# A change to a kernel

A Trainium2 kernel in raw Bass. Each change is traced through the code before it is run; then its result is given, and at the end why.

## The inputs

From the reference program:

~~~python
kernel_name = 'mk_early_fusion_embed_d2_tok_img768_r4_c01d93'
~~~

The reference program's inputs, by name, type and shape:

~~~text
x: float32 [16, 3, 112, 112]
x_txt: int32 [16, 77]
mask_BS_i1_0: int32 [16, 77]
L0_tok_W: float32 [192, 3840]
L0_tok_b: float32 [192]
L0_tok_gamma: float32 [192]
L0_tok_beta: float32 [192]
L0_txt_word_emb: float32 [30522, 192]
L0_txt_pos_emb: float32 [128, 192]
L0_txt_type_emb: float32 [2, 192]
L0_txt_ln_gamma: float32 [192]
L0_txt_ln_beta: float32 [192]
L0_attn_proj: float32 [64, 16]
L0_attn_ln1_g: float32 [192]
L0_attn_ln1_b: float32 [192]
L0_attn_ln2_g: float32 [192]
L0_attn_ln2_b: float32 [192]
L0_attn_W1: float32 [192, 768]
L0_attn_b1: float32 [768]
L0_attn_W2: float32 [768, 192]
L0_attn_b2: float32 [192]
L0_ffn_enc_w: float32 [192, 64]
L0_ffn_enc_b: float32 [64]
L0_ffn_sw_w: float32 [64, 8]
L0_ffn_sw_b: float32 [8]
L0_ffn_w1: float32 [8, 192, 64]
L0_ffn_b1: float32 [8, 64]
L0_ffn_w2: float32 [8, 64, 192]
L0_ffn_b2: float32 [8, 192]
L1_attn_W_q: float32 [192, 192]
L1_attn_W_k: float32 [192, 192]
L1_attn_W_v: float32 [192, 192]
L1_attn_W_o: float32 [192, 192]
L1_ffn_frac: float32 [2, 256]
L1_ffn_Wq: float32 [192, 192]
L1_ffn_bq: float32 [192]
L1_ffn_Wk: float32 [192, 192]
L1_ffn_bk: float32 [192]
L1_ffn_Wv: float32 [192, 192]
L1_ffn_bv: float32 [192]
L1_ffn_Wo: float32 [192, 192]
L1_ffn_bo: float32 [192]
L1_ffn_gamma: float32 []
L1_ffn_ln1_g: float32 [192]
L1_ffn_ln1_b: float32 [192]
L1_ffn_ln2_g: float32 [192]
L1_ffn_ln2_b: float32 [192]
L1_ffn_Wg: float32 [4, 192]
L1_ffn_bg: float32 [4]
L1_ffn_W1: float32 [4, 192, 768]
L1_ffn_b1: float32 [4, 768]
L1_ffn_W2: float32 [4, 768, 192]
L1_ffn_b2: float32 [4, 192]
~~~

## The kernel

This version passes the check below. Parts that the changes do not touch are left out, as marked.

~~~python
from contextlib import ExitStack
import concourse.bass as bass
from concourse import mybir
F32 = mybir.dt.float32
BF16 = mybir.dt.bfloat16
I32 = mybir.dt.int32
ALU = mybir.AluOpType
ACT = mybir.ActivationFunctionType
AX = mybir.AxisListType
B = 16
TI = 49
TT = 77
T = TI + TT
D = 192
KC = 96
# ... lines 16 to 27 left out
F = 768
FC = F // 128
HK = 64
NH = D // HK
FP = FC // 2
G = 4
GT = G * T
NG = B // G
# ... lines 36 to 38 left out
E1 = 4
# ... lines 40 to 42 left out
TB = D - TA
# ... lines 44 to 47 left out
def program(nc, p1, tokw, tok_b, ids, types, word_emb, type_emb, rows_in, text_in, eps_in, vecs, favor_in, f_w1, f_b1, f_w2,
            enc_w, sw_w, x_w1, x_b1, x_w2, x_b2, a_w, g_w, gate_w, gate_bias, m_w1, m_b1, m_w2, m_b2, gamma,
            rope, ident_in, centre_in, same_in, causal_in, expand_in, iota_in, out):
    with ExitStack() as ctx:
# ... lines 52 to 55 left out
        bank = ctx.enter_context(nc.psum_tensor("bank", [128, 8, 512], F32))
# ... lines 57 to 74 left out
        xhid = fbuf[:, 0:C0 * GT].rearrange("p (f t) -> p f t", f=C0)
        xsn = fbuf[0:T, C0 * GT:C0 * GT + G * D].rearrange("p (t d) -> p t d", t=G)
# ... lines 77 to 82 left out
        w_f1 = sb("w_f1", [128, NH, FP, 128])
        w_fb1 = sb("w_fb1", [128, FC])
        w_f2 = sb("w_f2", [128, FC, D])
# ... lines 86 to 93 left out
        w_gate = sb("w_gate", [128, NH, E1])
        gate_b = sb("gate_b", [T, E1])
        w_mb1 = sb("w_mb1", [128, E1, FC])
        w_mb2 = sb("w_mb2", [E1, D])
        w_m1 = sb("w_m1", [128, E1, NH, FP, 128])
        w_m2 = sb("w_m2", [128, E1, FC, D])
# ... lines 100 to 111 left out
        hid = work[:, 0:FC * GT].rearrange("p (f t) -> p f t", f=FC)
        acc = work[0:T, FC * GT:FC * GT + G * D].rearrange("p (t d) -> p t d", t=G)
        twice = work[0:T, FC * GT + G * D:FC * GT + 3 * G * D].rearrange("p (t c r d) -> p t c r d", t=G, c=NH, r=2)
        xt3 = sb("xt3", [128, NH, GT])
        pairs = fbuf[0:T, 0:2 * G * D].rearrange("p (t c r d) -> p t c r d", t=G, c=NH, r=2)
# ... lines 117 to 163 left out
        enct = sb("enct", [R0 + 1, GT])
# ... lines 165 to 171 left out
        oht = sb("oht", [E0, GT])
        ohtb = sb("ohtb", [E0, GT], BF16)
# ... lines 174 to 176 left out
        def S(name):
            if name not in sems:
                sems[name] = sem(name)
            return sems[name]
        early = [(ident[:], ident_in[0]), (w_f[:], favor_in), (rowtab[:], rows_in), (typerows[:], type_emb.partition_broadcast(T)),
                 (types_sb[:], types), (tokb[:], tok_b), (textrow[:], text_in), (epsrow[:], eps_in)]
        weights = [(w_f1[:], f_w1), (w_fb1[:], f_b1),
                   (w_f2[:], f_w2), (w_enc[:], enc_w), (w_sw[:], sw_w), (w_x1[:], x_w1), (w_xb1[:], x_b1),
                   (w_x2[:], x_w2), (w_xb2[:], x_b2), (iota8[:], iota_in), (w_a[:], a_w), (ropes[:], rope),
                   (centre[:], centre_in), (same[:], same_in), (w_g[:], g_w), (gamma_sb[:], gamma.partition_broadcast(T)),
                   (w_gate[:], gate_w), (gate_b[:], gate_bias.partition_broadcast(T)), (w_mb1[:], m_b1), (w_mb2[:], m_b2)]
        late = [(w_m1[:], m_w1), (w_m2[:], m_w2)]
        NW = len(weights)
        block = ctx.enter_context(nc.Block())
        @block.sync
        def _(sp):
            sp.dma_start(ids_sb[:], ids).then_inc(S("ids_in"), 16)
            for u in range(PF // 2):
                cs = slice(2 * u, 2 * u + 2)
                sp.dma_start(tokw_sb[:, cs], tokw[:, cs]).then_inc(S(f"tok_in{u}"), 16)
                sp.dma_start(grids[:, 0, cs], p1[0, :, cs].rearrange("p c (n y x) -> p c n y x", n=G, y=8)).then_inc(S(f"tok_in{u}"), 16)
            sp.dma_start(grids[:, 1], p1[1].rearrange("p c (n y x) -> p c n y x", n=G, y=8)).then_inc(S("p1_in1"), 16)
            sp.dma_start(vec[:], vecs.partition_broadcast(T)).then_inc(S("vec_in"), 16)
            for k in range(2, NG):
                sp.wait_ge(S("tok_mm"), k - 1)
                sp.dma_start(grids[:, k % 2], p1[k].rearrange("p c (n y x) -> p c n y x", n=G, y=8)).then_inc(S("p1_in1" if k % 2 else "tok_in0"), 16)
                if k == 2:
                    for dst, src in weights:
                        sp.dma_start(dst, src).then_inc(S("weights_in"), 16)
            for dst, src in late:
                sp.dma_start(dst, src).then_inc(S("late_in"), 16)
            for b, n in ((0, G), (G, G), (2 * G, G), (3 * G, 2), (3 * G + 2, 2)):
                sp.wait_ge(S("final"), b + n)
                sp.dma_start(out[b:b + n].rearrange("b t d -> t b d"), stream[:, b:b + n, :]).then_inc(S("out_done"), 16)
            sp.wait_ge(S("out_done"), 16 * (NG + 1))
        def hidden_bank(k, c):
            return (6, 3 if k == NG - 1 else 7)[c % 2]
        def mask_bank(k, c):
# ... lines 215 to 220 stand in the diff
            return not isinstance(k, int) or 0 <= k < B
        @block.gpsimd
        def _(pool):
            nc.gpsimd.memset(ones[:], 1.0).then_inc(S("pool_const"), 1)
            nc.gpsimd.memset(feps[:], 1e-4).then_inc(S("pool_const"), 1)
            nc.gpsimd.memset(halves[:, 0, :], -0.5).then_inc(S("pool_const"), 1)
            nc.gpsimd.memset(halves[:, 1, :], 0.5).then_inc(S("pool_const"), 1)
            nc.gpsimd.memset(xpad[:], 0.0).then_inc(S("pool_const"), 1)
            pool.wait_ge(S("pool_const"), 5)
            nc.gpsimd.memset(xpad[:, :, :, ONE:ONE + 1], 1.0).then_inc(S("pool_const"), 1)
            nc.gpsimd.memset(qp[:, :, :, :, T:TQ], 1e-4).then_inc(S("pool_const"), 1)
            pool.wait_ge(S("ids_in"), 16)
            for b in range(B):
                pool.indirect_dma_start(stream[TI:T, b, :], None, word_emb, bass.IndirectOffsetOnAxis(ids_sb[:, b:b + 1], 0)).then_inc(S(f"words_in{b // G}"), 16)
            pool.dma_start(identb[:], ident_in[0]).then_inc(S("cast_in"), 16)
            pool.dma_start(causal[:], causal_in).then_inc(S("cast_in"), 16)
            pool.dma_start(expand[:], expand_in).then_inc(S("cast_in"), 16)
            pool.wait_ge(S("pool_const"), 7)
            rs = [0]
            def inverse_deviation(P, n, lo=0):
                rs[0] += 1
                pool.wait_ge(S("var_ready"), rs[0])
                nc.gpsimd.tensor_tensor(rstd[0:P, lo:lo + n], var[0:P, lo:lo + n], halves[0:P, 0, 0:n], ALU.pow).then_inc(S("rstd_ready"), 1)
            def attention_tokens(n, k):
                if n == "a":
                    if inside(k - G):
                        pool.wait_ge(S("a_xtmm"), k - G + 1)
                    dst = xs[:, k % G, :]
                else:
                    dst = x1[:, k, :]
                nc.gpsimd.tensor_scalar(dst, stream[:, k, :], mean[:, k:k + 1], rstd[:, k:k + 1],
                                        ALU.subtract, ALU.mult).then_inc(S(n + "_xs"), 1)
            def causal_slot(s):
                if inside(s + 5):
                    attention_tokens("a", s + 5)
                if inside(s):
                    probs = prt[:, s % 2].rearrange("p j (c t) -> p (j c) t", t=T)
# ... lines 258 to 357 left out
        def _(dve):
# ... lines 359 to 432 left out
            def finished_moments(x, k, eps, dst):
                rows, mean_, var_, msum_, mdif_ = (group(x[part], k % NG) for part in ("st", "mean", "var", "msum", "mdif"))
                nc.vector.tensor_tensor(msum_, rows[:, :, 1], rows[:, :, 4], ALU.add)
                nc.vector.tensor_tensor(mdif_, rows[:, :, 1], rows[:, :, 4], ALU.subtract)
                done(nc.vector.tensor_tensor(var_, rows[:, :, 2], rows[:, :, 5], ALU.add))
# ... lines 438 to 441 left out
            def text_sums(k):
                rows = slice(0, T)
                words = stream[rows, G * k:G * k + G, :]
                dve.wait_ge(S(f"words_in{k}"), 16 * G)
                done(nc.vector.tensor_tensor(words, words, rowtab[rows, 0, :].unsqueeze(1).to_broadcast([T, G, D]), ALU.add))
                for b in range(G * k, G * k + G):
                    ins = nc.vector.scalar_tensor_tensor(stream[rows, b, :], typerows[rows, 1, :], typef[rows, b:b + 1], stream[rows, b, :],
# ... lines 449 to 535 left out
            def doubled(shift, r, dst=twice):
                nc.vector.tensor_tensor(dst[:, :, :, r, :], xs[:].rearrange("p t (c d) -> p t c d", d=HK),
                                        vec[:, shift, :].rearrange("p (c d) -> p c d", d=HK).unsqueeze(1).to_broadcast([T, G, NH, HK]),
# ... lines 539 to 650 left out
            def take_routes(k):
                dve.wait_ge(S("x_oht"), k + 1)
                nc.vector.tensor_copy(oht[:], bank[0:E0, 0, 0:GT])
                nc.vector.tensor_copy(ohtb[:], bank[0:E0, 0, 0:GT]).then_inc(S("x_ohts"), 1)
            def masked(k, c):
                dve.wait_ge(S("x_hid"), C0 * k + c + 1)
                dve.wait_ge(S("x_mask"), C0 * k + c + 1)
                nc.vector.tensor_tensor(xhid[:, c, :], xhid[:, c, :], bank[:, mask_bank(k, c), 0:GT], ALU.mult).then_inc(S("x_masked"), 1)
# ... lines 659 to 793 left out
                    attended("g", s - 1)
                if inside(s + 1):
                    scaled_queries(s + 1)
                if inside(s + 3):
                    keys(s + 3)
                if inside(s + 2):
                    variances(s + 2)
                if inside(s - 2):
                    count_attended("g", s - 2)
            ready = []
            for s in range(FILL, B + 2 + LEAD):
                causal_slot(s)
                if s >= G + 1 and (s - 1) % G == 0 and inside(s - G - 1):
                    stats[0] += G
                    deviations(T, G, 1e-5, s - G - 1)
                q = s - LEAD
                standard_slot(q)
                if q in (5, 9, 13, 17):
                    stats[0] += G
                    ready.append(deviations(T, G, 1e-5, q - 5))
                if q == 9:
                    mixture_rows(0)
                if q in (10, 11):
                    mixture_pairs(0, q - 10)
            dve.wait_ge(S("g_sum"), B)
            def expert_sums(g, e, ts=range(G)):
                for t in ts:
                    dve.wait_ge(S("n_y"), 2 * NG + 16 * g + (4 * e + (t | 1) + 1))
                    if e == 2:
                        dve.wait_ge(S("m_bsum"), 4 * g + (t + 1))
                    elif e > 0:
                        dve.wait_ge(S("m_acc"), 16 * g + (4 * e + t - 3))
                    start = pairs[:, t, :, 0, :] if e == 0 else acc[:, t, :].rearrange("p (c d) -> p c d", d=HK)
                    y = bank[0:T, 4 + t // 2, t % 2 * D:(t % 2 + 1) * D]
                    nc.vector.scalar_tensor_tensor(acc[:, t, :].rearrange("p (c d) -> p c d", d=HK), y.rearrange("p (c d) -> p c d", d=HK),
                                                   pe_[:, t, E1 + e:E1 + e + 1], start, ALU.mult, ALU.add).then_inc(S("m_acc"), 1)
            def mixture_slot(g):
# ... lines 831 to 837 stand in the diff
                done(first_of(o1, p4, 2))
                done(nc.vector.scalar_tensor_tensor(lg[:, :, 0:E1], o1, -2.0, p4, ALU.mult, ALU.add))
                done(first_of(o2, lg[:, :, 0:E1], 2))
                done(nc.vector.tensor_tensor(o1, o1, o2, ALU.add))
                nc.vector.tensor_tensor(pe_[:, :, E1:2 * E1], o1, p4, ALU.mult).then_inc(S("m_comb"), 1)
                dve.wait_ge(S("m_comb"), g + 1)
                expert_sums(g, 0)
                dve.wait_ge(S("m_combt"), g + 1)
                nc.vector.tensor_copy(oht[0:E1, :], bank[0:E1, 0, 0:GT]).then_inc(S("m_combts"), 1)
                expert_sums(g, 1)
                for t in range(G):
                    dve.wait_ge(S("m_b"), g + 1)
                    dve.wait_ge(S("m_acc"), 16 * g + (4 + t + 1))
                    nc.vector.tensor_tensor(acc[:, t, :], acc[:, t, :], bank[0:T, t // 2, t % 2 * D:(t % 2 + 1) * D], ALU.add).then_inc(S("m_bsum"), 1)
                if g + 1 < NG:
                    mixture_rows(g + 1)
                    mixture_pairs(g + 1, 0)
                    mixture_pairs(g + 1, 1)
                expert_sums(g, 2)
                if g < NG - 1:
                    expert_sums(g, 3)
                    final_moments(g, range(G))
                    final_rows(g, range(G), g + 1)
                else:
                    for p in range(2):
                        expert_sums(g, 3, range(2 * p, 2 * p + 2))
                        final_moments(g, range(2 * p, 2 * p + 2))
                    for p in range(2):
                        final_rows(g, range(2 * p, 2 * p + 2), g + 1 + p)
                dve.wait_ge(S("final"), G * g + G)
            def final_moments(g, ts):
                dve.wait_ge(S("m_acc"), 16 * g + 12 + ts[-1] + 1)
                for t in ts:
                    ins = nc.vector.bn_stats(st[:, t, :], acc[:, t, :])
                done(ins)
                moments(T, len(ts), 1e-5, done, ts[0]).then_inc(S("m_var"), 1)
            def final_rows(g, ts, n):
# ... lines 875 to 884 left out
        def _(act):
# ... lines 886 to 890 left out
            def take_images(k):
# ... lines 892 to 894 left out
                nc.scalar.activation(tokt[:, 0:G * TI], bank[:, 5 if k == 1 else 4, 0:G * TI], ACT.Identity, bias=tokb[:, 0:1]).then_inc(S("tok_sb"), 1)
                nc.scalar.activation(tokt[:, G * TI:G * TI * 3 // 2], bank[:, 5 if k == 1 else 4, G * TI:G * TI * 3 // 2], ACT.Identity,
                                     bias=tokb[:, 1:2]).then_inc(S("tok_sb"), 1)
            def raw_norms(k):
                act.wait_ge(S("raw_ready"), k + 1)
                for b in range(G * k, G * k + G):
                    nc.scalar.activation(stream[:, b, :], stream[:, b, :], ACT.Identity, bias=raw["back"][:, b:b + 1],
                                         scale=raw["rstd"][:, b:b + 1]).then_inc(S("raw_norm"), 1)
            def first_norm(b):
                act.wait_ge(S("emb_ready"), b // G + 1)
                nc.scalar.activation(x1[:, b, :], stream[:, b, :], ACT.Identity, bias=emb["back"][:, b:b + 1],
                                     scale=emb["rstd"][:, b:b + 1]).then_inc(S("f_x1"), 1)
            def second_norm(k):
# ... lines 908 to 910 left out
                nc.scalar.activation(fx[:, k % 2, :], stream[:, k, :], ACT.Identity, bias=back2[:, k:k + 1],
                                     scale=scale2[:, k:k + 1]).then_inc(S("f_xs"), 1)
            def gelu_tokens(g, t):
                act.wait_ge(S("n_xtmm"), G * g + t + 1)
                nc.scalar.copy(xt3[:, :, t * T:(t + 1) * T], bank[:, t % 2 if g else 4, 0:NH * T].rearrange("p (c t) -> p c t", c=NH)).then_inc(S("n_xt"), 1)
            def gelu_pair(g, p):
                act.wait_ge(S("n_hmm"), FP * g + p + 1)
                for h in range(2):
                    f = 2 * p + h
                    nc.scalar.activation(hid[:, f, :], bank[:, 2 + h, 0:GT], ACT.Gelu, bias=w_fb1[:, f:f + 1]).then_inc(S("n_hid"), 1)
            def kernel_slot(s):
                if inside(s + 4):
                    second_norm(s + 4)
                if inside(s + 1):
# ... lines 925 to 927 left out
                    nc.scalar.activation(ek[:, (s + 1) % 2], ek[:, (s + 1) % 2], ACT.Identity, bias=feps[0:T, 0:1]).then_inc(S("f_ek"), 1)
# ... lines 929 to 957 left out
            def doubled_tokens(g, ts=range(G)):
                for t in ts:
                    act.wait_ge(S("n_xtmm"), B + G * g + t + 1)
                    nc.scalar.copy(xt3[:, :, t * T:(t + 1) * T], bank[:, mixture_bank(g, t), 0:NH * T].rearrange("p (c t) -> p c t", c=NH)).then_inc(S("n_xt"), 1)
            def route_tokens(k):
                act.wait_ge(S("x_xtmm"), k + 1)
                nc.scalar.copy(xtg[0:KC, :, :], bank[0:KC, 0:2, 0:GT]).then_inc(S("x_xt"), 1)
            def encoded(k):
                act.wait_ge(S("x_encmm"), k + 1)
                nc.scalar.copy(enct[0:R0, :], bank[0:R0, 0, 0:GT]).then_inc(S("x_enc"), 1)
# ... lines 968 to 970 left out
            def routed_hidden(k, c):
                act.wait_ge(S("x_hmm"), C0 * k + c + 1)
                nc.scalar.activation(xhid[:, c, :], bank[:, hidden_bank(k, c), 0:GT], ACT.Gelu, bias=w_xb1[:, c:c + 1]).then_inc(S("x_hid"), 1)
# ... lines 974 to 1021 left out
            def take_attended(n, k):
                act.wait_ge(S(n + "_otmm"), k + 1)
                nc.scalar.copy(ot[0:KC, 0, :, :], bank[0:KC, 6, 0:NK * T].rearrange("p (c t) -> p c t", c=NK)).then_inc(S(n + "_ot"), 1)
            def causal_slot(s):
                if inside(s + 2):
                    take_heads("a", s + 2)
                if inside(s + 3):
                    act.wait_ge(S("a_vmm"), s + 4)
                    nc.scalar.copy(vpad[:, (s + 3) % VB, :, 0:HD], bank[0:T, 4, 256:256 + D].rearrange("p (h d) -> p h d", d=HD)).then_inc(S("a_v"), 1)
                if inside(s + 4):
                    act.wait_ge(S("a_xtmm"), s + 5)
                    nc.scalar.copy(xt[0:KC, s % 2, :, :], bank[0:KC, 4, 0:NK * T].rearrange("p (c t) -> p c t", c=NK)).then_inc(S("a_xt"), 1)
                if inside(s - 1):
                    take_output("a", s - 1)
                if inside(s):
                    exponentials("a", s)
                if inside(s + 1):
                    take_shifted("a", s + 1)
                if inside(s - 1):
                    take_attended("a", s - 1)
            def standard_slot(s):
                if inside(s + 2):
                    take_heads("g", s + 2)
                if inside(s - 1):
                    take_output("g", s - 1)
                if inside(s + 4):
                    act.wait_ge(S("g_xtmm"), s + 5)
                    nc.scalar.copy(xtc[:, s % 2].rearrange("p a c t -> p (a c t)"), bank[0:KC + 1, 4, 0:2 * NK * T]).then_inc(S("g_xt"), 1)
                if inside(s):
                    exponentials("g", s)
                if inside(s - 1):
                    take_attended("g", s - 1)
                if inside(s + 3):
                    act.wait_ge(S("g_qvmm"), s + 4)
                    nc.scalar.copy(pads[:, s % 3, 0, :, 0:HD], bank[0:T, 4, 0:D].rearrange("p (h d) -> p h d", d=HD)).then_inc(S("g_qv"), 1)
                    nc.scalar.copy(vpad[:, (s + 4) % VB, :, 0:HD], bank[0:T, 4, D:2 * D].rearrange("p (h d) -> p h d", d=HD)).then_inc(S("g_qv"), 1)
                if inside(s + 1):
                    take_shifted("g", s + 1)
# ... lines 1060 to 1066 stand in the diff
                network_slot(s)
            for s in range(FILL, B + 2 + LEAD):
# ... lines 1069 to 1085 stand in the diff
            for g in range(NG):
                mixture_slot(g)
        @block.tensor
        def _(pe):
            mm = nc.tensor.matmul
            def image_product(k, w, grid, part, dy, dx, first, last):
                if part == 0:
                    return mm(bank[:, 5 if k == 1 else 4, 0:G * TI], w[:, 0:TA], grid[:, :, dy:dy + 7, dx:dx + 7], start=first, stop=last,
                              skip_group_check=True)
                for q in range(2):
                    ins = mm(bank[TB * q:TB * q + TB, 5 if k == 1 else 4, G * TI:G * TI * 3 // 2], w[:, TA:D],
                             grid[:, 2 * q:2 * q + 2, dy:dy + 7, dx:dx + 7], start=first, stop=last, skip_group_check=True)
                return ins
            def image_products(k, lo, hi):
                taps = ((1, 1), (1, 0), (0, 1), (0, 0))
                for n in range(lo, hi):
                    part, c, shift = n // (PF * SHIFTS), (n % (PF * SHIFTS)) // SHIFTS, n % SHIFTS
                    if n == 0:
                        if k > 1:
                            pe.wait_ge(S("tok_sb"), 2)
                        if k > 2:
                            pe.wait_ge(S("tok_in"), 2 * k)
                        pe.wait_ge(S("p1_in1" if k % 2 else "tok_in0"), 16 * ((k + 1) // 2) if k % 2 else 48)
                    dy, dx = taps[shift]
                    ins = image_product(k, tokw_sb[:, c, 1 + shift, :], grids[:, k % 2, c], part, dy, dx, n % (PF * SHIFTS) == 0,
                                        n % (PF * SHIFTS) == PF * SHIFTS - 1)
                if hi == 2 * PF * SHIFTS:
                    ins.then_inc(S("tok_mm"), 1)
            def first_image_products():
                taps = ((1, 1), (1, 0), (0, 1), (0, 0))
                for u in range(PF // 2):
                    pe.wait_ge(S(f"tok_in{u}"), 32)
                    pe.wait_ge(S("tokw_ready"), (3, 5, 8)[u])
                    for c in (2 * u, 2 * u + 1):
                        for part in range(2):
                            for shift in range(SHIFTS):
                                dy, dx = taps[shift]
                                ins = image_product(0, tokw_sb[:, c, 1 + shift, :], grids[:, 0, c], part, dy, dx, c == 0 and shift == 0 and part == 0,
                                                    c == PF - 1 and shift == SHIFTS - 1)
                ins.then_inc(S("tok_mm"), 1)
            def images_back(k, p):
# ... lines 1127 to 1130 left out
                for i in range(2):
                    n = 2 * p + i
                    nc.tensor.transpose(back[:, i * D:i * D + TA], tokt[:, n * TI:(n + 1) * TI], ident[:])
                    rows = slice(TB * p, TB * p + TB)
                    ins = nc.tensor.transpose(back[:, i * D + TA:(i + 1) * D], tokt[rows, (G + i) * TI:(G + i + 1) * TI], ident[rows, rows])
# ... lines 1136 to 1156 left out
            def token_features(x, which, first, name):
                for c in range(NQ):
                    for j in range(2):
                        ins = mm(bank[0:T, first + j, c * 2 * M:(c + 1) * 2 * M], x[halves_of(j), c * T:(c + 1) * T], w_f[halves_of(j), which, :],
# ... lines 1161 to 1173 left out
            def kernel_slot(s):
# ... lines 1175 to 1182 left out
                if inside(s):
# ... lines 1184 to 1186 left out
                    for c in range(NQ):
                        for j in range(2):
                            n = 2 * c + j
                            ins = mm(bank[:, 3, n * 2 * PAD:(n + 1) * 2 * PAD], ek[:, s % 2, j, c * 2 * M:(c + 1) * 2 * M],
# ... lines 1191 to 1193 left out
                if inside(s + 2):
                    pe.wait_ge(S("f_kd"), s + 3)
                    mm(bank[0:T, 0, 384:384 + HEADS], ones[:], kdiag[:], start=True, stop=True).then_inc(S("f_kb"), 1)
                if inside(s + 1):
                    pe.wait_ge(S("f_ekexp"), s + 2)
                    for c in range(NQ):
                        for j in range(2):
                            ins = mm(bank[:, 1 + j, c * T:(c + 1) * T], w_f[halves_of(j), 1, :], xsh[halves_of(j), c * T:(c + 1) * T],
# ... lines 1202 to 1209 left out
                if inside(s):
# ... lines 1211 to 1214 left out
                    for c in range(NQ):
                        for j in range(2):
                            ins = mm(bank[HK * j:HK * j + HK, 7, c * TQ:(c + 1) * TQ], cb[:, 2 * c + j, :], qp[:, s % 2, j, c, :],
# ... lines 1218 to 1234 left out
            def gelu_tokens(g, t):
                pe.wait_ge(S("n_xs"), 2 * g + 2)
                if g == 0 and t > 0:
                    pe.wait_ge(S("n_xt"), t)
                elif t >= 2:
                    pe.wait_ge(S("n_xt"), G * g + t - 1)
                for c in range(NH):
# ... lines 1242 to 1247 left out
            def gelu_hidden(g, p):
                pe.wait_ge(S("n_xt"), G * g + G)
                pe.wait_ge(S("n_hid"), FC * g + 2 * p)
                if p < 2 and g > 1:
                    pe.wait_ge(S("x_masked"), C0 * (g - 1))
                for c in range(NH):
                    for h in range(2):
                        ins = mm(bank[:, 2 + h, 0:GT], w_f1[halves_of(h), c, p, :], xt3[halves_of(h), c, :], start=(c == 0), stop=(c == NH - 1))
                ins.then_inc(S("n_hmm"), 1)
            def gelu_outputs(g, pair):
                if g > 1:
                    pe.wait_ge(S("x_sum"), G * (g - 1))
                for i in range(2):
                    t = 2 * pair + i
                    for f in range(FC):
                        if t == 0:
                            pe.wait_ge(S("n_hid"), FC * g + f + 1)
                        ins = mm(bank[0:T, 4 + pair, i * D:(i + 1) * D], hid[:, f, t * T:(t + 1) * T], w_f2[:, f, :],
                                 start=(f == 0), stop=(f == FC - 1))
                ins.then_inc(S("n_y"), 1)
            def route_tokens(k):
                pe.wait_ge(S("x_xs"), k + 1)
                for c in range(NK):
                    for t in range(G):
                        ins = nc.tensor.transpose(bank[0:KC, c, t * T:(t + 1) * T], xsn[:, t, c * KC:(c + 1) * KC], ident[0:T, 0:T])
                ins.then_inc(S("x_xtmm"), 1)
            def doubled_tokens(g, ts):
                pe.wait_ge(S("n_xs"), 2 * (NG + g) + 2)
                for t in ts:
                    if t >= 2:
                        pe.wait_ge(S("n_xt"), B + G * g + t - 1)
                    for c in range(NH):
                        ins = nc.tensor.transpose(bank[:, mixture_bank(g, t), c * T:(c + 1) * T], pairs[:, t, c, :, :].rearrange("p r d -> p (r d)"), ident[0:T, 0:T])
                    ins.then_inc(S("n_xtmm"), 1)
            def gates(g):
                pe.wait_ge(S("n_xt"), B + G * g + G)
                for r in range(G // 2):
                    for c in range(NH):
# ... lines 1286 to 1292 stand in the diff
                pe.wait_ge(S("n_hid"), FC * NG + 2 * max(pair - 1, 0))
# ... lines 1294 to 1300 stand in the diff
                    if t == 0:
                        pe.wait_ge(S("n_hid"), FC * NG + chunks + f + 1)
                    ins = mm(bank[0:T, 4 + t // 2, t % 2 * D:(t % 2 + 1) * D], hid[:, f, t * T:(t + 1) * T], w[:, f, :], start=(f == 0), stop=(f == FC - 1))
                ins.then_inc(S("n_y"), 1)
            def encode(k):
                pe.wait_ge(S("x_xt"), k + 1)
                pe.wait_ge(S("tail_ready"), 1)
                for c in range(NK):
                    kc = KC + (c == NK - 1)
                    ins = mm(bank[0:R0, 0, 0:GT], w_enc[0:kc, c, :], xtg[0:kc, c, :], start=(c == 0), stop=(c == NK - 1))
                ins.then_inc(S("x_encmm"), 1)
            def logits(k):
                pe.wait_ge(S("x_enc"), k + 1)
                for t in range(G):
                    ins = mm(bank[0:T, 1, t * E0:(t + 1) * E0], enct[:, t * T:(t + 1) * T], w_sw[:], start=True, stop=True)
                ins.then_inc(S("x_logits"), 1)
            def routes(k):
                pe.wait_ge(S("x_onehot"), k + 1)
                for t in range(G):
                    ins = nc.tensor.transpose(bank[0:E0, 0, t * T:(t + 1) * T], onehot[:, t, :], ident[0:T, 0:T])
                ins.then_inc(S("x_oht"), 1)
            def routed_hidden(k, c):
                if c == 0:
                    pe.wait_ge(S("f_at"), B)
                    pe.wait_ge(S("x_ohts"), k + 1)
                    if k == NG - 1:
                        pe.wait_ge(S("x_masked"), C0 * k)
                if c >= 2:
                    pe.wait_ge(S("x_hid"), C0 * k + c - 1)
                    pe.wait_ge(S("x_masked"), C0 * k + c - 1)
                for h in range(NK):
                    ins = mm(bank[:, hidden_bank(k, c), 0:GT], w_x1[:, h, c * 128:(c + 1) * 128], xtg[0:KC, h, :], start=(h == 0), stop=(h == NK - 1))
                ins.then_inc(S("x_hmm"), 1)
                if c < 2 and k + 1 < NG:
                    pe.wait_ge(S("n_hid"), FC * (k + 2))
                mm(bank[:, mask_bank(k, c), 0:GT], expand[:, c * 128:(c + 1) * 128], ohtb[:], start=True, stop=True).then_inc(S("x_mask"), 1)
            def routed_outputs(k, ts=range(G)):
                if k + 1 < NG and ts[0] == 0:
                    pe.wait_ge(S("n_sum"), 2 * (k + 1) + 2)
                for t in ts:
                    y = bank[0:T, out_bank(k, t), t % 2 * D:(t % 2 + 1) * D]
                    for c in range(C0):
                        if t == 0:
                            pe.wait_ge(S("x_masked"), C0 * k + c + 1)
                        mm(y, xhid[:, c, t * T:(t + 1) * T], w_x2[:, c, :], start=(c == 0), stop=False)
                    ins = mm(y, oht[:, t * T:(t + 1) * T], w_xb2[:], start=False, stop=True)
# ... lines 1347 to 1400 left out
            def scores(n, k):
# ... lines 1402 to 1404 left out
                if n == "a":
                    if k == 0:
                        pe.wait_ge(S("x_sum"), B)
                    for j in range(QB):
                        mm(bank[0:T, j, 0:SB], identb[0:T, 0:T], causal[:], start=True, stop=False, skip_group_check=True)
                for c in range(NQ):
                    cols = slice(c * T, c * T + T)
                    for j in range(QB):
                        ins = mm(bank[0:T, j, cols], qkt[strip(j), k % 3, 0, cols], qkt[strip(j), k % 3, 1, cols],
                                 start=(n == "g"), stop=True, skip_group_check=True)
                ins.then_inc(S(n + "_s"), 1)
            def shifted_scores(n, k):
# ... lines 1417 to 1419 left out
                for c in range(NQ):
                    cols = slice(c * T, c * T + T)
                    for j in range(QB):
                        ins = mm(bank[0:T, j, cols], qkt[strip1(j), k % 3, 1, cols], qpt[strip1(j), cols], start=True, stop=True)
# ... lines 1424 to 1445 left out
            def values(n, k):
# ... lines 1447 to 1451 left out
                for c in range(NQ):
                    cols = slice(c * T, c * T + T)
                    for j in range(QB):
                        ins = mm(bank[PAD * j:PAD * j + PAD, 6, cols], vpad[:, (k + (n == "g")) % VB, QB * c + j, :], prt[:, k % 2, j, cols],
# ... lines 1456 to 1467 left out
            def output_projection(n, w, k):
                pe.wait_ge(S(n + "_ot"), k + 1)
                for c in range(NK):
                    kc = KC + (c == NK - 1 and n == "g")
                    ins = mm(bank[0:T, 6, 256:256 + D], ot[0:kc, 0, c, :], w[0:kc, c, 3 * D:4 * D], start=(c == 0), stop=(c == NK - 1))
                ins.then_inc(S(n + "_o"), 1)
            def project(out_, tokens, w, rows, col, width):
                for c in range(NK):
                    ins = mm(out_, tokens[0:rows, c, :], w[0:rows, c, col:col + width], start=(c == 0), stop=(c == NK - 1))
# ... lines 1477 to 1496 left out
                if inside(s):
                    shifted_scores("a", s)
                if inside(s - 1):
                    output_back("a", s - 1)
                if inside(s + 3):
                    pe.wait_ge(S("a_v"), s + 4)
                    if inside(s + 4):
                        pe.wait_ge(S("a_xt"), s + 5)
                    project(bank[0:T, 4, 0:2 * D], xt[:, (s + 3) % 2], w_a, KC, 0, 2 * D).then_inc(S("a_qkmm"), 1)
                if inside(s + 1):
                    shifted_queries("a", s + 1)
                if inside(s - 1):
                    attended_transposes("a", s - 1)
            def centred_products(k):
                pe.wait_ge(S("g_k"), k + 1)
                pe.wait_ge(S("g_qv"), 2 * k + 2)
                for c in range(NQ):
                    keys = pads[:, k % 3, 1, QB * c:QB * c + QB, :]
                    ins = mm(bank[:, 4, c * QB * HD:(c + 1) * QB * HD], keys.rearrange("p h d -> p (h d)"), keys[:, :, 0:HD],
                             start=True, stop=True)
                ins.then_inc(S("g_c"), 1)
            def query_forms(k):
                pe.wait_ge(S("g_cb"), k + 1)
                pe.wait_ge(S("g_qkt"), k + 1)
                for c in range(NQ):
                    ins = mm(bank[0:T, 7, 256 + c * QB * HD:256 + (c + 1) * QB * HD], qkt[:, k % 3, 0, c * T:(c + 1) * T], cbd[:, c, :],
                             start=True, stop=True)
                ins.then_inc(S("g_cq"), 1)
            def centred_tokens(k):
                pe.wait_ge(S("g_xs"), k + 1)
                if inside(k - 2):
                    pe.wait_ge(S("g_cb"), k - 1)
                if inside(k - 1):
                    pe.wait_ge(S("g_xt"), k)
                rows = KC + 1
                for c in range(NK):
                    nc.tensor.transpose(bank[0:rows, 4, c * T:(c + 1) * T], x1w[:, k, c * KC:c * KC + rows], ident[0:T, 0:T])
# ... lines 1534 to 1540 stand in the diff
                    centred_products(s + 2)
                if inside(s - 2):
                    output_projection("g", w_g, s - 2)
                if inside(s + 2):
                    head_transposes("g", s + 2)
                if inside(s - 1):
                    values("g", s - 1)
                if inside(s + 4):
                    centred_tokens(s + 4)
                if inside(s):
                    shifted_scores("g", s)
                if inside(s - 1):
                    output_back("g", s - 1)
                if inside(s + 3):
                    pe.wait_ge(S("g_xt"), s + 4)
# ... lines 1556 to 1561 stand in the diff
                    query_forms(s + 2)
                if inside(s + 3):
                    if inside(s + 4):
                        pe.wait_ge(S("g_xt"), s + 5)
                    elif inside(s + 2):
                        pe.wait_ge(S("g_cb"), s + 3)
                    project(bank[0:T, 4, 0:2 * D], xtc[:, (s + 3) % 2, 0], w_g, KC + 1, 0, 2 * D).then_inc(S("g_qvmm"), 1)
                if inside(s + 1):
                    shifted_queries("g", s + 1)
            pe.wait_ge(S("weights_in"), 16 * NW)
            for s in range(NG + 1):
                network_slot(s)
            pe.wait_ge(S("tail_ready"), 2)
            for s in range(FILL, B + 2 + LEAD):
# ... lines 1576 to 1600 stand in the diff
                        doubled_tokens(g + 1, (0, 1))
                    for t in range(G):
                        if t % 2 == 0 and E1 * g + e > 0:
                            pe.wait_ge(S("m_acc"), G * (E1 * g + e - 1) + t + 2)
                        outputs(w_m2[:, e], t, FC * (E1 * g + e))
                        if t == 1 and e == E1 - 1 and g + 1 < NG:
                            doubled_tokens(g + 1, (2, 3))
                    if e == 1:
                        pe.wait_ge(S("m_combts"), g + 1)
                        for t in range(G):
                            ins = mm(bank[0:T, t // 2, t % 2 * D:(t % 2 + 1) * D], oht[0:E1, t * T:(t + 1) * T], w_mb2[:], start=True, stop=True)
                        ins.then_inc(S("m_b"), 1)
            for g in range(NG):
                mixture_slot(g)
def kernel(**inputs):
    import numpy as np
    import concourse.bacc as bacc
    from concourse.bass_utils import run_bass_kernel_spmd
    a = {k: np.asarray(x) for k, x in inputs.items()}
    nc = bacc.Bacc("TRN2", target_bir_lowering=False, num_devices=1)
    half = 8
    def quadrant_rows(w):
        n = w.shape[0]
        w = w.reshape(n, 2, half, 2, half, 3).transpose(0, 1, 3, 2, 4, 5)
        return w.reshape(n, 2, 2, half * half * 3)
    x = a["x"].reshape(B, 3, 14, half, 14, half)
    blocks = np.arange(-1, 15) % 14
    x = x[:, :, blocks][:, :, :, :, blocks]
    x = x.reshape(B, 3, 8, 2, half, 8, 2, half).transpose(3, 6, 4, 7, 1, 0, 2, 5)
    p1 = x.reshape(PF, 128, NG, G, 8, 8).transpose(2, 1, 0, 3, 4, 5).reshape(NG, 128, PF, G * 64)
    wt = quadrant_rows(a["L0_tok_W"].reshape(D * 5, 16, 16, 3)).reshape(D, 5, 2, 2, D)
    wt = np.stack([wt[:, 0, ::-1, ::-1]] + [wt[:, k] for k in range(1, 5)])
    tokw = wt.reshape(5, D, PF, 128).transpose(3, 2, 0, 1)
    def chunks(w, k=KC):
        return w.reshape(w.shape[0] // k, k, w.shape[1]).transpose(1, 0, 2)
    def paired(w):
        n = w.shape[1] // 256
        return w.reshape(NH, HK, n, 2, 128).transpose(3, 1, 0, 2, 4).reshape(128, NH, n, 128)
# ... lines 1639 to 1652 left out
    rows = np.zeros((T, 3, D), np.float32)
    rows[TI:, 0] = a["L0_txt_pos_emb"][:TT]
    rows[:, 1] = np.where(image, a["L0_tok_gamma"], a["L0_txt_ln_gamma"])
    rows[:, 2] = np.where(image, a["L0_tok_beta"], a["L0_txt_ln_beta"])
# ... lines 1657 to 1674 left out
    arrays = {
        "p1": p1, "tokw": tokw, "tok_b": tokb, "ids": a["x_txt"].T, "types": types,
        "word_emb": a["L0_txt_word_emb"], "type_emb": a["L0_txt_type_emb"], "rows_in": rows, "text_in": text, "eps_in": eps,
        "vecs": vecs, "favor_in": favor, "f_w1": paired(a["L0_attn_W1"]), "f_b1": a["L0_attn_b1"].reshape(FC, 128).T,
# ... lines 1679 to 1683 left out
        "gate_w": np.tile(a["L1_ffn_Wg"].T.reshape(NH, HK, E1).transpose(1, 0, 2), (2, 1, 1)), "gate_bias": a["L1_ffn_bg"],
        "m_w1": np.stack([paired(w) for w in a["L1_ffn_W1"]], axis=1),
        "m_b1": a["L1_ffn_b1"].reshape(E1, FC, 128).transpose(2, 0, 1),
        "m_w2": a["L1_ffn_W2"].reshape(E1, FC, 128, D).transpose(2, 0, 1, 3), "m_b2": a["L1_ffn_b2"],
# ... lines 1688 to 1697 left out
~~~

## The check

Each version is built for the chip and then run in the instruction-level simulator with its race detector on. The run must end, and the outputs must be finite and agree with the reference within bounds. A version can fail by a data race, a semaphore race, a deadlock, NaN or inf, wrong values, a read of memory that it has not written, or a refusal by the build. The simulator fills memory that was never written with NaN and refuses most reads of bytes that still belong to an earlier tile. The race detector takes semaphore waits and drains, with what follows from them, as order. Queue order serves between TensorE's matmuls and transposes, except in the row-tile case below; on another engine it does not order a compute instruction's write after an earlier compute instruction's read, whatever the distance. It also counts as data races, when nothing orders them, two engines on one PSUM bank and 32-partition quadrant, reads included; two matmuls from different row tiles of one tiling mode into one bank and quadrant; and two Pool instructions in which different Q7 cores both read or both write the same 16 partitions, the cores being counted from each operand's start partition. A wait on an engine's compute instruction covers its earlier compute instructions. Most reads of SBUF or PSUM bytes last written under another tensor's name are refused, padding included.

## Change 1, to the kernel above

~~~diff
--- before.py
+++ after.py
@@ -215,6 +215,12 @@
             return (2, 1 if k == NG - 1 else 3)[c % 2]
         def out_bank(k, t):
             return (0 if k == NG - 1 else 4) + t // 2
+        def pair_bank(pair, h):
+            if pair < 3:
+                return ((4, 7), (2, 3), (0, 1))[pair][h]
+            return 2 + 4 * (pair % 2) + h
+        def gate_bank(g, h):
+            return 2 + h if g == 0 else h
         def mixture_bank(g, t):
             return (4, 7)[t % 2] if g == 0 else t % 2
         def inside(k):
@@ -831,7 +837,7 @@
                 dve.wait_ge(S("m_logits"), g + 1)
                 raw = lg[:, :, E1:2 * E1]
                 done(nc.vector.tensor_tensor(raw.rearrange("p (r h) e -> p h r e", h=2),
-                                             bank[0:T, 0:2, 0:2 * E1].rearrange("p h (r e) -> p h r e", e=E1),
+                                             bank[0:T, gate_bank(g, 0):gate_bank(g, 1) + 1, 0:2 * E1].rearrange("p h (r e) -> p h r e", e=E1),
                                              gate_b[:].unsqueeze(1).unsqueeze(1).to_broadcast([T, 2, 2, E1]), ALU.add))
                 softmax(E1, raw, "m", g + 1)
                 p4, o1, o2 = pe_[:, :, 0:E1], onehot[:, :, 0:E1], one2[:, :, 0:E1]
@@ -1060,7 +1066,7 @@
             def expert_hidden(g, e, f):
                 pair = FP * (E1 * g + e) + f // 2
                 act.wait_ge(S("n_hmm"), FP * NG + pair + 1)
-                nc.scalar.activation(hid[:, f, :], bank[:, 2 + 4 * (pair % 2) + f % 2, 0:GT], ACT.Relu, bias=w_mb1[:, e, f:f + 1]).then_inc(S("n_hid"), 1)
+                nc.scalar.activation(hid[:, f, :], bank[:, pair_bank(pair, f % 2), 0:GT], ACT.Relu, bias=w_mb1[:, e, f:f + 1]).then_inc(S("n_hid"), 1)
             nc.scalar.activation(spare[:], ident[0:1, 0:1], ACT.Gelu)
             act.wait_ge(S("weights_in"), 16 * NW)
             for s in range(NG + 1):
@@ -1069,17 +1075,17 @@
                 causal_slot(s)
                 q = s - LEAD
                 standard_slot(q)
-                if q in (14, 15):
-                    doubled_tokens(0, (2 * q - 28, 2 * q - 27))
-                if q == 16:
-                    expert_hidden(0, 0, 0)
-                    expert_hidden(0, 0, 1)
+                if q in (13, 14):
+                    doubled_tokens(0, (2 * q - 26, 2 * q - 25))
+                if q in (15, 16, 17):
+                    expert_hidden(0, 0, 2 * q - 30)
+                    expert_hidden(0, 0, 2 * q - 29)
             def mixture_slot(g):
                 for e in range(E1):
                     if e == 1:
                         act.wait_ge(S("m_lg"), g + 1)
                         nc.scalar.activation(lg[:, :, 0:E1], lg[:, :, 0:E1], ACT.Exp).then_inc(S("m_exp"), 1)
-                    for f in range(2 if E1 * g + e == 0 else 0, FC):
+                    for f in range(FC if E1 * g + e == 0 else 0, FC):
                         expert_hidden(g, e, f)
                 if g + 1 < NG:
                     doubled_tokens(g + 1)
@@ -1286,7 +1292,7 @@
                         for h in range(2):
                             rows = slice(HK * h, HK * h + HK)
                             t = 2 * r + h
-                            ins = mm(bank[0:T, h, r * E1:(r + 1) * E1], xt3[rows, c, t * T:(t + 1) * T], w_gate[rows, c, :],
+                            ins = mm(bank[0:T, gate_bank(g, h), r * E1:(r + 1) * E1], xt3[rows, c, t * T:(t + 1) * T], w_gate[rows, c, :],
                                      start=(c == 0), stop=(c == NH - 1))
                 ins.then_inc(S("m_logits"), 1)
             def hidden_pair(w, p, pair):
@@ -1294,7 +1300,7 @@
                 for c in range(NH):
                     for h in range(2):
                         rows = slice(HK * h, HK * h + HK)
-                        ins = mm(bank[:, 2 + 4 * (pair % 2) + h, 0:GT], w[rows, c, p, :], xt3[rows, c, :], start=(c == 0), stop=(c == NH - 1))
+                        ins = mm(bank[:, pair_bank(pair, h), 0:GT], w[rows, c, p, :], xt3[rows, c, :], start=(c == 0), stop=(c == NH - 1))
                 ins.then_inc(S("n_hmm"), 1)
             def outputs(w, t, chunks):
                 for f in range(FC):
@@ -1534,7 +1540,22 @@
                 for c in range(NK):
                     ins = mm(bank[0:rows, 4, (NK + c) * T:(NK + c + 1) * T], x1w[:, k, c * KC:c * KC + rows], centre[:], start=True, stop=True)
                 ins.then_inc(S("g_xtmm"), 1)
+            def mixture_begin(s):
+                if s == B - 2:
+                    doubled_tokens(0, (2, 3))
+                if s == B - 1:
+                    pe.wait_ge(S("late_in"), 16 * len(late))
+                    pe.wait_ge(S("n_xt"), B + G)
+                    hidden_pair(w_m1[:, 0], 0, 0)
+                if s == B:
+                    hidden_pair(w_m1[:, 0], 1, 1)
+                if s == B + 1:
+                    hidden_pair(w_m1[:, 0], 2, 2)
+                    pe.wait_ge(S("n_hid"), FC * NG + 4)
+                    gates(0)
             def standard_slot(s):
+                if s == B + 1:
+                    mixture_begin(s)
                 if inside(s + 1):
                     scores("g", s + 1)
                 if inside(s + 2):
@@ -1556,6 +1577,8 @@
                     if inside(s + 2):
                         pe.wait_ge(S("g_qkt"), s + 3)
                     project(bank[0:T, 7, 0:D], xtc[:, (s + 3) % 2, 1], w_g, KC + 1, 2 * D, D).then_inc(S("g_kmm"), 1)
+                if s in (B - 2, B - 1, B):
+                    mixture_begin(s)
                 if inside(s - 1):
                     attended_transposes("g", s - 1)
                 if inside(s + 2):
@@ -1576,25 +1599,22 @@
                 causal_slot(s)
                 q = s - LEAD
                 standard_slot(q)
-                if q in (14, 15):
+                if q == 13:
                     pe.wait_ge(S("g_prod"), B)
-                    doubled_tokens(0, (2 * q - 28, 2 * q - 27))
-                if q == 16:
-                    pe.wait_ge(S("late_in"), 16 * len(late))
-                    gates(0)
-                    hidden_pair(w_m1[:, 0], 0, 0)
+                    doubled_tokens(0, (0, 1))
             def mixture_slot(g):
                 if g > 0:
                     gates(g)
                 for e in range(E1):
-                    for p in range(1 if E1 * g + e == 0 else 0, FP):
+                    for p in range(FP if E1 * g + e == 0 else 0, FP):
                         if e == 1 and p == FP - 1:
                             pe.wait_ge(S("m_comb"), g + 1)
                             for t in range(G):
                                 ins = nc.tensor.transpose(bank[0:E1, 0, t * T:(t + 1) * T], pe_[:, t, E1:2 * E1], ident[0:T, 0:T])
                             ins.then_inc(S("m_combt"), 1)
-                        if E1 * g + e == 0 and p == 1:
+                        if E1 * g + e == 1 and p == 0:
                             pe.wait_ge(S("g_sum"), B)
+                            pe.wait_ge(S("m_lg"), 1)
                         hidden_pair(w_m1[:, e], p, FP * (E1 * g + e) + p)
                     if e == E1 - 1 and g + 1 < NG:
                         pe.wait_ge(S("m_bsum"), G * g + G)
~~~

### Trace

1. The hunks in order.
- Helpers: `pair_bank` maps pair 0 to banks 4,7, pair 1 to 2,3, pair 2 to 0,1, and later pairs to `2 + 4 * (pair % 2) + h`. `gate_bank` gives 2,3 for g=0, else 0,1.
- DVE `mixture_slot`: reads the gate logits through `gate_bank`.
- ACT `expert_hidden`: reads `pair_bank(pair, f % 2)`.
- ACT slots: xt3 copies at q=13,14; hid chunks 0..5 at q=15,16,17; the e=0 loop in `mixture_slot(0)` becomes empty.
- PE `gates` and `hidden_pair`: new banks.
- PE `mixture_begin`: tokens 2,3 in slot 14, pair 0 in slot 15, pair 1 in slot 16, pair 2 and gates at the start of slot 17.
- PE slot loop: tokens 0,1 after slot 13, behind `g_prod >= 16`.
- PE `mixture_slot(0)`: no e=0 pairs; `g_sum` and the new `m_lg >= 1` wait move to pair 3.

2. Counts. B=16, G=4, NG=4, FC=6, FP=3, so FC*NG=24 and FP*NG=12. ACT makes `n_xt` 17,18 at the end of slot 13 and 19,20 at the end of slot 14. `n_hid` is 26 after slot 15, 28 after 16 and 30 after 17. PE raises `n_hmm` to 13, 14, 15 in slots 15, 16, 17. The waits `FP * NG + pair + 1` ask for 13, 14, 15. The empty ranges, `range(3, 3)` on PE and `range(6, 6)` on ACT, match, so no pair is issued or consumed twice. q reaches 17, since s ends at B+1+LEAD.

3. Do tokens 0,1 come too early for banks 4 and 7? Slot 13 holds the last `centred_products(15)`, which waits `g_k >= 16` and `g_qv >= 32`; the k rows of bank 7 and q,v rows of bank 4 have then been read. `query_forms(15)` waits `g_cb >= 16` and `g_qkt >= 16`, so the centred products in bank 4 are consumed. Its own output, bank 7 columns 256 on, is left. The printed wait `g_prod >= B` stands before `doubled_tokens(0, (0, 1))`. The body incrementing `g_prod` is left out. DVE calls `variances(s + 2)` in slot s, thus `variances(15)` in slot 13, which fits a product of that output.

4. Could that wait deadlock? DVE slot 13 calls `attended("g", 12)`, `scaled_queries(14)` and `variances(15)`. PE slot 13 has by then issued `scores("g", 14)`, `output_back("g", 12)` and `query_forms(15)`. If `g_prod` comes from `variances`, nothing in it needs PE slot 14. A `g_prod` raised in `scaled_queries(15)` would be a slot late, but no printed line says so.

5. Other users of banks 4 and 7 after slot 13. Slots 14 and later have no `project`, `centred_tokens`, `centred_products`, `head_transposes` or `query_forms`, because their indices exceed 15. `shifted_queries("g", 15)` in slot 14 remains, and its bank is left out, as is `output_back`'s. Values, attended transposes and projection use bank 6. No printed line puts the two unseen outputs in 4 or 7, so no fault can be claimed.

6. Tokens 2,3 in slot 14: t=2 waits `n_xt >= 17` and t=3 waits `n_xt >= 18`, which are ACT's copies out of banks 4 and 7 respectively. The source `pairs` is complete: DVE calls `mixture_pairs(0, ...)` at q=10,11, and `n_xs >= 10` is waited. The order is held by semaphores.

7. Slot 15, pair 0. It waits `late_in >= 32` and `n_xt >= 20`; `late` has two transfers of 16. `n_xt >= 20` covers xt3 and all ACT reads of banks 4,7. Does PE block on something ACT cannot reach? ACT slot 14 needs `shifted_scores(14)`, `attended_transposes(13)` and `shifted_queries(15)`, all issued in PE slot 14. ACT does not need slot 15 for its copies. The two row tiles h=0,1 write different banks, 4 and 7, so their concurrency meets no shared bank.

8. Slot 16, pair 1 writes banks 2,3. Those held `shifted_scores("g", 15)` from slot 15, read by ACT's `exponentials("g", 15)`. Its own wait `n_hid >= 24` is stale and gives nothing. But `output_projection("g", w_g, 14)` earlier in slot 16 executes `pe.wait_ge(S("g_ot"), 15)`. ACT raises that in `take_attended("g", 14)`, which follows `exponentials("g", 15)` in ACT slot 15. A wait on ACT's instruction covers its earlier ones, so both banks are free of that reader. The h=0 and h=1 products again take separate banks.

9. Slot 17, pair 2 writes banks 0,1. The same `g_ot >= 15`, then `n_hid >= 26`, precede it. The next wait, `n_hid >= 28`, covers the Relu reads of pair 1 in banks 2,3 before `gates(0)` writes there. ACT reaches 28 at the end of slot 16, needing `attended_transposes(15)`, already issued in PE slot 16. There is no circular wait. Gates alternate row tiles with h, and each h has its own bank. The first matmul of each group uses `start=(c == 0)`; the r groups are completed in turn, so clearing bits harms no open group.

10. The DVE logits slice is `bank[0:T, 2:4, 0:8]`, two banks with eight columns, same shape as before. `m_logits` increments on the last gate matmul, for h=1. Does it cover h=0 products? The Trainium skill's TensorE page says matmuls complete in program order, and the check counts earlier instructions too.

11. Who overwrites banks 2,3 next? Pair 4, e=1, p=1, by 2+4*0+h. Before pair 3 PE waits `m_lg >= 1`. ACT uses `m_lg` to start Exp on lg, so it follows the softmax preparation and the preceding `done(...)` logit read. The softmax body is left out, but that consumer requires the raw logits first. ACT's e=1 Exp now comes straight after slot 17, before `expert_hidden(0, 1, 0)`, so it does not wait for pair 3. DVE needs only `g_sum` and `m_logits`, both fed by issued work.

12. Outputs for e=0 use banks 4,5. Before t=0, f=0 the wait is `n_hid >= 25`, the Relu that read pair 0's bank 4. By f=5 it is 30, before t=2 writes bank 5. The attention output work before it reached ACT through `g_ot >= 16` in slot 17. So these writes follow the evacuation.

13. Pair 3 takes banks 6,7. `g_sum >= 16` protects the final projection in 6, and its `n_hid >= 28` covers bank 7's pair 0 read. Pair 5 waits 32, covering pair 3. At e=1, p=2 `pe_` transposes enter bank 0; outputs had waited 30, covering pair 2's reads. Later `m_b` uses banks 0,1, also clear.

14. Is hid overwritten before outputs read it? ACT's e=1 chunk 0 waits `n_hmm >= 16`, raised by pair 3 after the e=0 outputs, so the readers are covered. For the earlier hid writes in slots 15..17, the last printed readers are the gelu outputs. `work` may have other views in omitted lines; none printed conflicts. `w_mb1` follows ACT's `weights_in` wait.

15. Weighing: the riskiest new access is pair 1 into banks 2,3 in slot 16, closed by `pe.wait_ge(S(n + "_ot"), k + 1)` with k=14. The remaining doubts are the omitted site of `g_prod` and the bank of `shifted_queries`. No printed line leads to a failure, so the forecast is a pass.

Verdict before the run: it passes the check (chance of passing: 77 in 100).

### Result

The version passed the check. It also gave the right result on a Trainium2 chip.

## Why change 1 passed

A near version failed with a data race:

~~~text
PsumBankConflict: PSUM bank conflict (core 0): Activation READ(bank) and the earlier PE WRITE(bank) both use PSUM bank 4, partitions 0-31, and nothing orders them: the earlier instruction is PE instruction #3486 and engine Activation is only synchronized with PE instructions through #3480.
Prior Instruction I-9042 :  PE Matmult wait:S[n_hid]>=28 out=[dt.float32@bank_set+2048:[[4096, 126], [1, 192]]] in=[dt.float32@w_m2_set+576:[[4608, 128], [1, 192]], dt.float32@work_set+1512:[[5760, 128], [1, 126]]] start_tensor_calc=False stop_tensor_calc=False tile_size=(128, 128) tile_position=(0, 0) 
[cut]
~~~

From that version to this one:

~~~diff
--- before.py
+++ after.py
@@ -217,9 +217,9 @@
             return (0 if k == NG - 1 else 4) + t // 2
         def pair_bank(pair, h):
-            if pair in (0, 2):
-                return (4, 7)[h]
-            if pair == 1:
-                return 2 + h
+            if pair < 3:
+                return ((4, 7), (2, 3), (0, 1))[pair][h]
             return 2 + 4 * (pair % 2) + h
+        def gate_bank(g, h):
+            return 2 + h if g == 0 else h
         def mixture_bank(g, t):
             return (4, 7)[t % 2] if g == 0 else t % 2
@@ -838,5 +838,5 @@
                 raw = lg[:, :, E1:2 * E1]
                 done(nc.vector.tensor_tensor(raw.rearrange("p (r h) e -> p h r e", h=2),
-                                             bank[0:T, 0:2, 0:2 * E1].rearrange("p h (r e) -> p h r e", e=E1),
+                                             bank[0:T, gate_bank(g, 0):gate_bank(g, 1) + 1, 0:2 * E1].rearrange("p h (r e) -> p h r e", e=E1),
                                              gate_b[:].unsqueeze(1).unsqueeze(1).to_broadcast([T, 2, 2, E1]), ALU.add))
                 softmax(E1, raw, "m", g + 1)
@@ -1293,5 +1293,5 @@
                             rows = slice(HK * h, HK * h + HK)
                             t = 2 * r + h
-                            ins = mm(bank[0:T, h, r * E1:(r + 1) * E1], xt3[rows, c, t * T:(t + 1) * T], w_gate[rows, c, :],
+                            ins = mm(bank[0:T, gate_bank(g, h), r * E1:(r + 1) * E1], xt3[rows, c, t * T:(t + 1) * T], w_gate[rows, c, :],
                                      start=(c == 0), stop=(c == NH - 1))
                 ins.then_inc(S("m_logits"), 1)
@@ -1549,8 +1549,9 @@
                     hidden_pair(w_m1[:, 0], 0, 0)
                 if s == B:
-                    gates(0)
                     hidden_pair(w_m1[:, 0], 1, 1)
                 if s == B + 1:
                     hidden_pair(w_m1[:, 0], 2, 2)
+                    pe.wait_ge(S("n_hid"), FC * NG + 4)
+                    gates(0)
             def standard_slot(s):
                 if s == B + 1:
@@ -1614,4 +1615,5 @@
                         if E1 * g + e == 1 and p == 0:
                             pe.wait_ge(S("g_sum"), B)
+                            pe.wait_ge(S("m_lg"), 1)
                         hidden_pair(w_m1[:, e], p, FP * (E1 * g + e) + p)
                     if e == E1 - 1 and g + 1 < NG:
~~~

The easiest place to break was the start of `outputs` for expert 0. It writes bank 4 while later chunks of `hid` are still being made, waiting only for `FC * NG + chunks + f + 1`, which is 25 at f=0. Here pair 0 alone put hidden data in bank 4, and its chunk 0 Relu raises `n_hid` to 25. `((4, 7), (2, 3), (0, 1))[pair][h]` keeps pair 2 in banks 0 and 1.

In the near version pair 2 also used banks 4 and 7. The printed matmul has offset 2048, so bank 4, and weight offset 576 = 3 × 192, so f=3, with `n_hid` >= 28. The Activation read is not named; likely it is the Relu of chunk 4, whose completion gives 29. Nothing before f=4 waits for it. The message counts an unordered read and write of one bank and quadrant as a conflict; the Trainium skill's PSUM page describes that collision as a hardware error.

Banks 0 and 1 were the logits' place, so `gate_bank` sends group 0 to banks 2 and 3. `pe.wait_ge(S("n_hid"), FC * NG + 4)` clears pair 1 (28) first, and `pe.wait_ge(S("m_lg"), 1)` stands before pair 4 reuses them. The latter's increment is left out; no run shown has the logits in banks 2 and 3 without those two waits.

The trace in hindsight. The forecast was right. Step 12 decided it: 25 covers bank 4's Relu before the f=0 output, and pair 2 is elsewhere. Steps 9 to 11 close the moved logits. Step 15 named pair 1 in banks 2 and 3 as the riskiest access, whereas the near version failed on bank 4, which step 12 closes. Steps 3 and 4 rested on the left-out increment of `g_prod`, step 5 on the unseen banks of `shifted_queries` and `output_back`, step 11 on the left-out softmax, and step 14 on unseen views of `work`. The pass settles these for the checker. The chip run gave the right result.

To carry over. When early matmul pairs are given new PSUM banks, compare each pair's evacuation count with the first wait of the next writer of that bank, especially where that writer starts on the first chunk. Then trace whatever the move displaced, here the gate logits, through its own writer, reader and next reuse.
